# A change to a kernel

A Trainium2 kernel in raw Bass. Each change is traced through the code before it is run; then its result is given, and at the end why.

## The inputs

The reference program's inputs, by name, type and shape:

~~~text
x: float32 [625, 1024]
src: int32 [20625]
dst: int32 [20625]
edge_type_8: int32 [20625]
L0_gnn_weight: float32 [8, 1024, 1024]
L0_gnn_root: float32 [1024, 1024]
L0_gnn_bias: float32 [1024]
L0_gnn_w_gate: float32 [2048, 1024]
L0_gnn_b_gate: float32 [1024]
L0_ffn_weight_int8: int8 [1024, 1024]
L0_ffn_weight_scale: float32 [1024, 1]
L0_ffn_bias: float32 [1024]
L1_gnn_W: float32 [1024, 1024]
L1_gnn_b: float32 [1024]
L1_ffn_router_w: float32 [1024, 8]
L1_ffn_w1: float32 [8, 1024, 256]
L1_ffn_b1: float32 [8, 256]
L1_ffn_w2: float32 [8, 256, 1024]
L1_ffn_b2: float32 [8, 1024]
L1_ffn_sw1: float32 [1024, 256]
L1_ffn_sb1: float32 [256]
L1_ffn_sw2: float32 [256, 1024]
L1_ffn_sb2: float32 [1024]
~~~

## The kernel

This version passes the check below. Parts that the changes do not touch are left out, as marked.

~~~python
from contextlib import ExitStack
import numpy as np
import concourse.bass as bass
from concourse import mybir
F32 = mybir.dt.float32
F32R = mybir.dt.float32r
BF16 = mybir.dt.bfloat16
I32 = mybir.dt.int32
I8 = mybir.dt.int8
ALU = mybir.AluOpType
ACT = mybir.ActivationFunctionType
AX = mybir.AxisListType.X
N, D, R, E = 625, 1024, 8, 20625
P, C = 125, 5
NPAD = 626
# ... lines 16 to 18 left out
TG = 5
# ... lines 20 to 25 left out
HC = CAP // 2
# ... lines 27 to 30 left out
MAGIC = 12582912.0
# ... lines 32 to 42 left out
    def up(self, *events):
        self.n += self.step
        for ev in events:
            self.value_of[ev] = (self.sem, self.n)
        return self.sem, self.step
# ... lines 48 to 50 left out
    def wait_ge(self, sem, value):
        if self.had.get(id(sem), 0) < value:
            self.had[id(sem)] = value
            self.e.wait_ge(sem, value)
# ... lines 55 to 63 left out
class Banks:
# ... lines 65 to 67 left out
        self.turn, self.held, self.freed, self.of = 0, {}, [()] * NB, {}
    def take(self, name, *freed):
        while self.turn % NB in self.held.values():
            self.turn += 1
        b = self.turn % NB
        self.turn += 1
        self.held[name] = self.of[name] = b
        old = self.freed[b]
        self.freed[b] = freed or old
        return b, old
    def drop(self, *names):
        for name in names:
            del self.held[name]
def gnn_ffn_kernel(nc, x, src, dst, typ, w_root, w_rel, w_gate, w_gnn, w_e1, w_e2, w_s1, w_s2, w_int8,
# ... lines 82 to 90 left out
    with ExitStack() as ctx:
# ... lines 92 to 98 left out
        xq = sb("xq", [P, C, D], BF16, phx)
        xqT = sb("xqT", [128, 8, N], BF16, phx)
# ... lines 101 to 128 left out
        Uw = sb("U", [128, C, D], F32)
# ... lines 130 to 139 left out
        U, XL, BA, BB = Uw[0:P], XLw[0:P], BAw[0:P], BBw[0:P]
        ident = sb("ident", [128, 128], F32)
        identb = sb("identb", [128, 128], BF16)
# ... lines 143 to 152 left out
        qs = sb("qs", [P, 8], F32)
# ... lines 154 to 161 left out
        W8a = sb("W8a", [128, 4, D // 4], I32)
        ps = ctx.enter_context(nc.psum_tensor("ps", [128, NB, 512], F32))
# ... lines 164 to 192 left out
        uTh = sb("uTh", [128, 8, NPAD], F32R, ph3)
        uTl = sb("uTl", [128, 8, NPAD], F32R, ph3)
        sb("hole3", [P, 2 * C * D - 16 * NPAD], F32, ph3)
        X = sb("X", [P, C, D], F32, ph3)
        ph3.close()
        ph4 = ExitStack()
        sb("hole4", [128, 3 * C * D], F32, ph4)
        W8b = sb("W8b", [128, 4, D // 4], I32, ph4)
# ... lines 201 to 206 left out
        G = sb("G", [128, 2 * C, D], F32, ph6)
# ... lines 208 to 214 left out
        def count(name, step=1):
            counts.append(Count(ctx.enter_context(nc.semaphore(name)), value_of, step))
            return counts[-1]
        def at(*event):
            return value_of[event] if known else value_of.get(event, (None, 0))
        product = count("products_done")
        a_hi, v_lo = count("act_high_parts"), count("dve_low_parts")
        a_row, v_row, p_row = count("act_done"), count("dve_done"), count("pool_done")
        a_out, v_out = count("act_evicted"), count("dve_evicted")
# ... lines 224 to 246 left out
        banks = Banks()
# ... lines 248 to 266 left out
        for hf in range(2):
            for q in range(2):
                group(w_gate[hf * 4 + q], 128, *[("gate", hf, 4 * q + t) for t in range(4)])
# ... lines 270 to 281 left out
        G0, S1 = tile["gnn", 0, 0], tile["s1", 0]
# ... lines 283 to 285 left out
        def high_parts(e, on, to, split):
            for i in range(split[0], min(to, len(tiles))):
# ... lines 288 to 293 left out
                e.copy(h, s).then_inc(*a_hi.up(("hi", i)))
# ... lines 295 to 305 left out
        for a in range(0, NS * D // 128, 1526):
            n = min(1526, NS * D // 128 - a)
            zeros.append((xev[:, a:a + n], Z[:, 0:n]))
        zeros.append((eod[NS7:NS7 + 128, :], Z[:, 0:D]))
        x_stat = lambda k, c: (xTh[:, k, c * P:(c + 1) * P], xTl[:, k, c * P:(c + 1) * P])
        u_stat = lambda k, c: (uTh[:, k, c * P:(c + 1) * P], uTl[:, k, c * P:(c + 1) * P])
        hs_stat = lambda k, c: (hsh[:, k, c * P:(c + 1) * P], hsl[:, k, c * P:(c + 1) * P])
        h_part = lambda r, hf, c: hd[r, hf][:, c * 1024:(c + 1) * 1024]
        zx_place = lambda c, hf: stage[0:P, c // 2, c % 2 * 512:c % 2 * 512 + 512] if hf else He[:, c, :]
        adjacency = lambda r: accd[0:DUMMY, :].rearrange("(c p f) o -> p c (f o)", c=C, p=128)[:, :, r * N:(r + 1) * N]
        acr = [a[:].rearrange("p (c i) -> p c i", c=C) for a in acb]
        keep = [sm[:, 7, :], sm[:, 4, :]]
        whole, rest = whole_[:, 0:C, 0:N], rest_[:, 0:C, 0:N]
        part_of = lambda t, i, j: t[:, i, j * P:(j + 1) * P]
        pairs = [(i, j) for i in range(C) for j in range(i)]
        swaps = lambda c: [(i, j) for a, b in pairs[2 * c:2 * c + 2] for i, j in ((a, b), (b, a))] + [(c, c)]
        gathered = [Uw[:, i, :] for i in range(C)] + [G[:, i, :] for i in range(7, 10)] + [BAw[:], BBw[:]]
        own_order = [(0, 0), (1, 0), (0, 1), (1, 1), (2, 0), (2, 1), (3, 0), (3, 1), (4, 0), (4, 1)]
        xe_row = lambda n, j: (2 * (n % 2) + j, n * CAP + j * HC)
        own_tile = lambda j, hf: len(tiles) + 2 * j + hf
        def x_rows(e, to, c, landed, event):
            for r0, r1 in ((0, 128),) if c < C - 1 else ((0, 112), (112, P)):
                e.dma_start(to[r0:r1, c, :], x[c * P + r0:c * P + r1, :]).then_inc(*landed.up(*([event] if r1 >= P else [])))
        def expert_store(e, on, n):
            for j in range(2):
# ... lines 331 to 335 left out
        def sync(e, on):
            def load(g):
# ... lines 338 to 344 left out
                if name[0] == "gate" and g <= tiles[tile["gate", 0, 6]][0]:
# ... lines 346 to 363 left out
            for s in range(NHE):
                e.dma_start(Hp[P:128, s, :, :].bitcast(F32).rearrange("p a n -> p (a n)"), Z[0:128 - P, 0:D]).then_inc(*d_below.up(("rows below",)))
            e.dma_start(BBw[:], gbias.partition_broadcast(128)).then_inc(*d_bb.up(("gbias",)))
            on.wait_ge(*at("Z"))
            e.dma_start(Uw[P:128, C - 1, :], Z[0:128 - P, 0:D]).then_inc(*d_lane.up(("lanes of none",)))
# ... lines 369 to 381 left out
            for g in range(6, first("gate", 0, 0)):
# ... lines 383 to 390 left out
            for r in range(1, R):
# ... lines 392 to 399 left out
                if r in (3, 4):
                    load4("gate", 0, 4 * (r - 3))
            load4("gate", 1, 0)
# ... lines 403 to 405 left out
            load4("gate", 1, 4)
# ... lines 407 to 429 left out
            for c in range(C):
                for hf in range(2):
                    on.wait_ge(*at("y own", c, hf))
                    for rows in (slice(0, 112), slice(112, P)):
                        e.dma_start(out_v[rows, c, HALF[hf]], X[rows, c, HALF[hf]]).then_inc(*d_out.up(("out",)))
            on.wait_ge(*at("out"))
        def tensor(e, on):
            def turn(name, c, source, *ready):
                for q in range(2):
                    b, freed = banks.take((name, "turn", c, q), (name, "lo", c, q))
# ... lines 440 to 445 left out
                    ins.then_inc(*product.up((name, "turned", c, q)))
                    banks.drop((name, "turn", c, q))
            def three(b, i, stats, first, last):
                rows = tiles[i][2]
                mh, ml = rh[0:rows, i % RT, :], rl[0:rows, i % RT, :]
                sh, sl = stats
# ... lines 452 to 455 left out
            def by_tile(name, first, K, stat, freed, ready=(), also=None):
                took = [banks.take((*name, c), freed(c)) for c in range(C)]
                for k in range(K):
                    for c, (b, old) in enumerate(took):
# ... lines 460 to 463 left out
                        if k == K - 1:
                            ins.then_inc(*product.up((*name, c), *([("used", first + k)] if c == C - 1 else [])))
                        elif c == C - 1:
                            ins.then_inc(*product.up(("used", first + k)))
                    if also:
                        also(k)
                banks.drop(*[(*name, c) for c in range(C)])
            def by_chunk(name, first, K, stat, freed, ready, between, middle, lead=0):
                took = [banks.take((*name, c), freed(c)) for c in range(C)]
                for k in range(lead):
# ... lines 474 to 478 left out
                    ins.then_inc(*product.up(("used", first + k)))
                for c, (b, old) in enumerate(took):
                    for k in range(lead, K):
# ... lines 482 to 485 left out
                        if k == K - 1:
                            ins.then_inc(*product.up((*name, c), *([("used", first + k)] if c == C - 1 else [])))
                        elif c == C - 1:
                            ins.then_inc(*product.up(("used", first + k)))
# ... lines 490 to 492 left out
            def end_chunks(name):
                banks.drop(*[(*name, c) for c in range(C)])
            nothing = lambda c: None
            def keys_turned(k):
                if k == 1:
                    b, freed = banks.take(("keys",), ("key rows",))
# ... lines 499 to 502 left out
                    e.transpose(ps[:, b, 0:128], kc[:, 0:128], ident[:]).then_inc(*product.up())
                    e.transpose(ps[0:TILES - 128, b, 128:256], kc[:, 128:TILES], ident[:]).then_inc(*product.up(("keys turned",)))
                    banks.drop(("keys",))
            turn("n1", 0, U, ("n1", "norm", 0))
            for unit in range(R + 2):
                for hf in range(2):
                    freed = lambda c, unit=unit, hf=hf: ("u" if unit == 0 else "he", unit, c, hf) if unit else ("u", 0, c, hf)
                    first = unit_tile(unit, hf, 0)
                    if unit == 0 and hf == 0:
                        by_chunk(("unit", 0, 0), first, 8, x_stat, freed, lambda c: (("n1", "lo", c, 1),), nothing,
                                 lambda c: turn("n1", c + 1, U, ("n1", "norm", c + 1)) if c + 1 < C else None)
# ... lines 514 to 516 left out
            u_turn = lambda c: turn("un", c, U, ("u", R, c, 0), ("u", R, c, 1))
            a_stat = lambda r: lambda k, c: (Ar[:, r % 2, k, c * P:(c + 1) * P], None)
            def counts(r):
                b, freed = banks.take(("counts", r), ("numbers", r))
# ... lines 521 to 526 left out
                ins.then_inc(*product.up(("counts", r)))
                banks.drop(("counts", r))
            def most_turned(k):
                if k == 3:
                    b, freed = banks.take(("most",), ("most",))
# ... lines 532 to 534 left out
                    e.transpose(ps[0:1, b, 0:P], qs[:, 4:5], ident[0:P, 0:P]).then_inc(*product.up(("most turned",)))
                    banks.drop(("most",))
# ... lines 537 to 543 left out
                    if r == R - 2:
                        most_turned(k)
                freed = lambda hf: lambda c: ("u", r + 1, c, hf)
                by_tile(("spread", r, 0), tile["h", r, 0, 0], C, a_stat(r), freed(0), (("adj", r),), also)
                if r < R - 1:
                    by_tile(("spread", r, 1), tile["h", r, 1, 0], C, a_stat(r), freed(1), (("adj", r),), last_also)
            took = [banks.take(("many", i)) for i in range(7)]
            on.wait_ge(*at("flag"))
            with e.If(e.value_load(many[0:1, 0:1])):
# ... lines 553 to 562 stand in the diff
            for c in range(C):
                pair = [banks.take(("adj turn", c, v), ("at", c)) for v in range(2)]
                on.wait_ge(*at("self loops"))
                on.wait_ge(*at("degree"))
                for _, freed in pair:
                    for ev in freed:
                        on.wait_ge(*at(*ev))
                for n, (i, j) in enumerate(swaps(c)):
                    ins = e.transpose(ps[0:P, pair[n // 4][0], n % 4 * P:n % 4 * P + P], part_of(Atot, i, j), ident[0:P, 0:P])
                ins.then_inc(*product.up(("adj turned", c)))
                banks.drop(("adj turn", c, 0), ("adj turn", c, 1))
            b, freed = banks.take(("q max",), ("q max row",))
            on.wait_ge(*at("q max column"))
            for ev in freed:
                on.wait_ge(*at(*ev))
            e.transpose(ps[0:1, b, 0:P], qs[:, 0:1], ident[0:P, 0:P]).then_inc(*product.up(("q max turned",)))
            banks.drop(("q max",))
            b, freed = banks.take(("q all",), ("q scale",))
            on.wait_ge(*at("q max row"))
            for ev in freed:
                on.wait_ge(*at(*ev))
# ... lines 584 to 598 stand in the diff
            for c in range(C):
                if c + 2 < C:
# ... lines 601 to 611 stand in the diff
                if c > 1:
                    turn("n3", c - 2, U, ("n3", "norm", c - 2))
            by_chunk(("gnn", 0), G0, 8, u_stat, lambda c: ("g", c, 0), lambda c: (("n3", "lo", c, 1),),
                     lambda c: turn("n3", C - 2 + c, U, ("n3", "norm", C - 2 + c)) if c < 2 else None, nothing)
            end_chunks(("gnn", 0))
            by_chunk(("gnn", 1), tile["gnn", 1, 0], 8, u_stat, lambda c: ("g", c, 1), lambda c: (), nothing, nothing)
            end_chunks(("gnn", 1))
            took = [banks.take(("rest", c)) for c in range(C + 2)]
# ... lines 620 to 622 left out
            banks.drop(*[("rest", c) for c in range(C + 2)])
            for c in range(C):
                for hf in range(2):
                    b, freed = banks.take(("sum", c, hf), ("x3", c, hf))
# ... lines 627 to 634 left out
                    ins.then_inc(*product.up(("sum", c, hf), ("gnn end",)))
                    banks.drop(("sum", c, hf))
                    if hf == 1 and c > 1:
                        turn("n4", c - 2, U, ("n4", "norm", c - 2))
            def logits(v):
                v0, vn = HV[v]
                b, freed = banks.take(("logits", v), ("logits", v, "out"))
# ... lines 642 to 645 left out
                for k in range(8):
                    for n, (s, m) in enumerate(((rwh, uTh), (rwl, uTh), (rwh, uTl))):
                        ins = e.matmul(ps[0:8, b, 0:vn], s[:, k, :], m[:, k, v0:v0 + vn], start=k == 0 and n == 0, stop=k == 7 and n == 2)
                ins.then_inc(*product.up(("logits", v)))
                banks.drop(("logits", v))
            def expert_in(n, halves, i0, th, tl, ready, freed, closes, also=None):
                took = {(f, v): banks.take(("in", n, f, v), freed(f, v)) for f in range(2) for v in halves}
                for t4 in range(4):
                    mh, ml = rh[:, (i0 + t4) % RT, :], rl[:, (i0 + t4) % RT, :]
                    for (f, v), (b, old) in took.items():
# ... lines 656 to 659 left out
                        for kk in range(2):
                            k = 2 * t4 + kk
                            ws = slice(kk * 256 + f * 128, kk * 256 + (f + 1) * 128)
# ... lines 663 to 665 left out
                        ins.then_inc(*product.up(("in", n, f, v, t4), *done))
                    if also:
                        also(t4)
                banks.drop(*[("in", n, f, v) for f, v in took])
            def expert_turn(n):
                for j in range(2):
                    q, _ = xe_row(n, j)
                    for k4 in range(2):
                        b, freed = banks.take(("slots", n, j, k4), ("xel", n, j, k4))
# ... lines 675 to 680 left out
                        ins.then_inc(*product.up(("slots turned", n, j, k4)))
                        banks.drop(("slots", n, j, k4))
            def routed_in(n):
                expert_in(n, (0,), tile["e1", n, 0], xeh[:, n % 2], xel[:, n % 2], (("xel", n, 1, 1),), lambda f, v: ("hm", n, f, v), True)
            def routed_out(n):
                freed = (lambda j, hf: ("own low", j, hf)) if n == 7 else (lambda j, hf: ("eo", n, j, hf))
                took = {(j, hf): banks.take(("out", n, j, hf), freed(j, hf)) for hf in range(2) for j in range(2)}
                for hf in range(2):
                    for k in range(2):
                        i = tile["e2", n, hf, k]
                        mh, ml = rh[:, i % RT, :], rl[:, i % RT, :]
                        for j in range(2):
# ... lines 693 to 700 left out
                            ins.then_inc(*product.up(("out", n, j, hf, k), *([("used", i)] if j == 1 else [])))
                banks.drop(*[("out", n, j, hf) for j, hf in took])
            def second_biases(hf, chunks):
                for c in chunks:
                    b, freed = banks.take(("b2", c, hf), ("y b2", c, hf))
# ... lines 706 to 710 left out
                    e.matmul(ps[0:P, b, :], cT[:, c * P:(c + 1) * P], b2s[:, HALF[hf]], start=True, stop=True).then_inc(*product.up(("b2", c, hf)))
                    banks.drop(("b2", c, hf))
            logits(0)
            turn("n4", C - 2, U, ("n4", "norm", C - 2))
            turn("n4", C - 1, U, ("n4", "norm", C - 1))
            logits(1)
            b, freed = banks.take(("logits turn",), ("logits copied",))
# ... lines 718 to 723 left out
            ins.then_inc(*product.up(("logits turned",)))
            banks.drop(("logits turn",))
            def ranks(t4):
                if t4 == 2:
                    b, freed = banks.take(("rank",), ("ranks copied",))
# ... lines 729 to 734 left out
                    e.matmul(ps[0:P, b, 80:160], onesf[0:P, 0:P], m, start=True, stop=True).then_inc(*product.up(("ranks",)))
                    banks.drop(("rank",))
            shared = lambda v, closes: expert_in(8, (v,), S1, uTh, uTl, (("n4", "lo", C - 1, 1), ("pad again",)), lambda f, v: ("hm", 8, f, v), closes,
# ... lines 738 to 742 left out
            pair = [banks.take(("comb", v), ("cT half", v)) for v in range(2)]
# ... lines 744 to 749 left out
            ins.then_inc(*product.up(("comb turned",)))
            banks.drop(("comb", 0), ("comb", 1))
# ... lines 752 to 755 left out
            for n in range(6):
                routed_in(n + 1)
                expert_turn(n + 2)
                if n == 4:
                    trio = [banks.take(("s7", v), ("S7", v)) for v in range(3)]
# ... lines 761 to 768 left out
                    ins.then_inc(*product.up(("T7 turned",)))
# ... lines 770 to 776 left out
            def own(c, hf):
# ... lines 778 to 787 left out
                ins.then_inc(*product.up(("own", c, hf)))
            for c, hf in own_order:
                own(c, hf)
                banks.drop(("own", c, hf))
# ... lines 792 to 838 left out
        def scalar(e, on):
            split = [0]
            highs = lambda to: high_parts(e, on, to, split)
# ... lines 842 to 845 left out
            def norm(name, c, *ready):
# ... lines 847 to 849 left out
                e.activation(U[:, c, :], X[:, c, :], ACT.Identity, bias=sm[:, 2, c:c + 1], scale=sm[:, 3, c:c + 1]).then_inc(*a_row.up((name, "norm", c)))
            def turned(name, c, th, *over):
                for q in range(2):
                    b = banks.of[name, "turn", c, q]
                    on.wait_ge(*at(name, "turned", c, q))
                    for ev in over:
                        on.wait_ge(*at(*ev))
                    e.copy(th[:, 4 * q:4 * q + 4, c * P:(c + 1) * P], ps[:, b, 0:4 * P].rearrange("p (k n) -> p k n", k=4)).then_inc(
                        *a_out.up((name, "hi", c, q)))
# ... lines 859 to 868 left out
            def adjacency_copy(r):
# ... lines 870 to 878 left out
                e.copy(Ar[:, r % 2, :, :].rearrange("p c i -> p (c i)"), acb[r % 2][0:P, :]).then_inc(*a_row.up(("adj", r)))
# ... lines 880 to 883 left out
            highs(4)
            turned("n1", 0, xTh, ("pad",))
            root("n1", 1)
            highs(8)
            for c in range(C):
# ... lines 889 to 892 left out
                if c == 2:
                    highs(RT)
            g, s = 0, 0
            for unit in range(R + 2):
                for hf in range(2):
                    if unit or hf:
                        for k in range(8):
                            highs(unit_tile(unit, hf, k) + RT)
                            if unit == 0 and k == 2:
                                b = banks.of["keys",]
                                on.wait_ge(*at("keys turned"))
                                e.copy(krT[:, 0, :], ps[:, b, 0:128]).then_inc(*a_out.up())
                                e.copy(krT[0:TILES - 128, 1, :], ps[0:TILES - 128, b, 128:256]).then_inc(*a_out.up(("key rows",)))
# ... lines 906 to 914 left out
                    if unit and unit <= R:
                        for c in range(C):
# ... lines 917 to 920 left out
                            e.copy(Hp[0:P, (s + c) % NHE, 0, :], ps[0:P, banks.of["unit", unit, hf, c], :]).then_inc(*a_out.up(("he high", unit, c, hf)))
# ... lines 922 to 927 left out
            for hf in range(2):
                for c in range(C):
                    on.wait_ge(*at("he", R + 1, c, hf))
                    on.wait_ge(*at("unit", R + 1, 1, C - 1))
                    e.copy(ZX[:, c, HALF[hf]], zx_place(c, hf)).then_inc(*a_row.up(("zx copied", hf)))
            for r in range(R):
                if r + 1 < R:
                    adjacency_copy(r + 1)
                if 3 <= r <= 7:
# ... lines 937 to 939 left out
                    e.activation(XL[:, c, :], XL[:, c, :], ACT.Identity, bias=keep[0][:, c:c + 1], scale=sm[:, 3, c:c + 1]).then_inc(*a_row.up(("xn", c)))
            on.wait_ge(*at("degree"))
            e.activation(deg[:, 1, :], deg[:, 0, :], ACT.Sqrt).then_inc(*a_row.up(("degree root",)))
            highs(tile["gate", 0, 5])
            def x_plus_xn(c):
                on.wait_ge(*at("spread", R - 1, 1, C - 1))
                on.wait_ge(*at("xn", c))
                e.activation(X[:, c, :], XL[:, c, :], ACT.Identity, bias=mv[:, c, 0:1], scale=keep[1][:, c:c + 1]).then_inc(*a_row.up(("x plus xn", c)))
            over_u = (("flag",), ("counts", R - 1), ("spread", R - 2, 1, C - 1), ("total", R - 1))
# ... lines 949 to 966 stand in the diff
                    on.wait_ge(*at("w8"))
                    on.wait_ge(*at("x plus z", C - 1))
                    on.wait_ge(*at("z gap", C - 1))
                    e.copy(Wb[:, k, :], (W8a if k < 4 else W8b)[:, k % 4, :].bitcast(I8)).then_inc(*a_row.up(("wb", k)))
            int8_weights(*range(8))
            for c in range(C):
                root("n2", c)
                if c < C - 1:
                    norm("n2", c)
            for c in range(C):
                on.wait_ge(*at("adj turned", c))
                for n, (i, j) in enumerate(swaps(c)):
                    e.copy(part_of(AT, j, i), ps[0:P, banks.of["adj turn", c, n // 4], n % 4 * P:n % 4 * P + P]).then_inc(*a_out.up(("at", c)))
            def magic(c):
# ... lines 981 to 1003 stand in the diff
                    root("n3", c - 1)
                    norm("n3", c - 1)
                if c > 1:
                    turned("n3", c - 2, uTh)
            root("n3", C - 1)
            def g_high(c, hf):
                on.wait_ge(*at("g", c, hf))
                on.wait_ge(*at("inverse root"))
                on.wait_ge(*at("ffn", C - 1, 1))
                e.activation(gh[:, c, HALF[hf]], U[:, c, HALF[hf]], ACT.Copy, scale=deg[:, 3, c:c + 1]).then_inc(*a_row.up(("g high", c, hf)))
            turned("n3", C - 2, uTh)
            turned("n3", C - 1, uTh)
            highs(G0 + 18)
# ... lines 1017 to 1019 left out
            for c in range(C):
                if c > 1:
                    turned("n4", c - 2, uTh)
                root("n4", c)
                if c > 1:
                    highs(S1 + 2 + 2 * (c - 1))
                if c < C - 1:
                    norm("n4", c, ("g low", c, 0), ("g low", c, 1))
            def logits(v):
# ... lines 1029 to 1032 left out
                e.copy(lgT[:, v0:v0 + vv], ps[0:8, banks.of["logits", v], 0:vv]).then_inc(*a_out.up(("logits", v, "out")))
            def silu(n, v, o, *over):
                v0, vn = HV[v] if n == 8 else (0, CAP)
                for f in range(2):
# ... lines 1037 to 1040 left out
                    e.activation(o[:, f, v0:v0 + vn], ps[:, banks.of["in", n, f, v], 0:vn], ACT.Silu, bias=b1s[:, n, f:f + 1]).then_inc(
                        *a_out.up(("hm", n, f, v)))
            def slots(n):
                for j in range(2):
                    for k4 in range(2):
                        on.wait_ge(*at("slots turned", n, j, k4))
                        on.wait_ge(*(at("in", n - 2, 1, 0, 3) if n >= 2 else at("in", 8, 1, 1, 3)))
                        e.copy(xeh[:, n % 2, 4 * k4:4 * k4 + 4, j * HC:(j + 1) * HC],
                               ps[:, banks.of["slots", n, j, k4], 0:4 * HC].rearrange("p (k n) -> p k n", k=4)).then_inc(*a_out.up(("xeh", n, j, k4)))
            def routed_in(n):
                for t in range(4):
                    highs(tile["e1", n, t] + RT)
                silu(n, 0, hm[:, n % 2], ("out", n - 2, 1, 1, 1) if n >= 2 else ("gnn end",))
            def routed_out(n):
                for t in range(4):
                    highs(tile["e2", n, t // 2, t % 2] + RT)
                if n == 7:
                    for hf in range(2):
                        for j in range(2):
# ... lines 1060 to 1062 left out
                            e.copy(rh[0:HC, i % RT, :], ps[0:HC, banks.of["out", 7, j, hf], :]).then_inc(*a_out.up(("own high", j, hf)))
                    return
                for j, hf in ((0, 0), (0, 1), (1, 0), (1, 1)) if n < 6 else ((0, 0), (1, 0), (0, 1), (1, 1)):
# ... lines 1066 to 1071 left out
                    e.copy(EOs[:, m % 3, HALF[hf]], ps[0:HC, banks.of["out", n, j, hf], :]).then_inc(*a_out.up(("eo", n, j, hf)))
            logits(0)
            turned("n4", C - 2, uTh)
            turned("n4", C - 1, uTh)
            logits(1)
            on.wait_ge(*at("b2"))
            e.copy(b2s[:], EOs[0:K2, 0, :]).then_inc(*a_row.up(("b2 high",)))
            on.wait_ge(*at("centred"))
            e.activation(ga[2][:], ga[1][:], ACT.Exp).then_inc(*a_row.up(("exp",)))
            highs(S1 + RT)
            silu(8, 0, hsm, ("gnn end",))
            silu(8, 1, hsm, ("gnn end",))
            highs(S1 + RT + 4)
            on.wait_ge(*at("comb turned"))
            e.copy(cT[:, 0:4 * P], ps[0:K2, banks.of["comb", 0], 0:4 * P]).then_inc(*a_out.up(("cT half", 0)))
            e.copy(cT[:, 4 * P:N], ps[0:K2, banks.of["comb", 1], 0:P]).then_inc(*a_out.up(("cT half", 1), ("cT",)))
            highs(S1 + RT + 6)
# ... lines 1089 to 1091 left out
            for n in range(6):
                routed_in(n + 1)
                slots(n + 2)
                if n == 4:
# ... lines 1096 to 1098 left out
                    for j in range(2):
                        e.copy(S7[:, j, 0:4 * P], ps[0:HC, banks.of["s7", j], 0:4 * P]).then_inc(*a_out.up(("S7", j)))
                    e.copy(S7[:, :, 4 * P:N], ps[0:HC, banks.of["s7", 2], 0:2 * P].rearrange("p (j n) -> p j n", j=2)).then_inc(*a_out.up(("S7", 2)))
# ... lines 1102 to 1105 left out
        def vector(e, on):
            split = [0]
            lows = lambda to: low_parts(e, on, to, split)
            def stats(name, c, hf, source, *ready):
                for ev in ready:
                    on.wait_ge(*at(*ev))
                e.bn_stats(st[:, c, hf, :], source[:, c, HALF[hf]]).then_inc(*v_row.up((name, "stat", c, hf)))
# ... lines 1113 to 1134 left out
            def turned(name, c, th, tl):
                for q in range(2):
                    b = banks.of[name, "turn", c, q]
                    h, l = (t[:, 4 * q:4 * q + 4, c * P:(c + 1) * P] for t in (th, tl))
                    on.wait_ge(*at(name, "hi", c, q))
                    e.tensor_tensor(l, ps[:, b, 0:4 * P].rearrange("p (k n) -> p k n", k=4), h.bitcast(F32), ALU.subtract).then_inc(
                        *v_out.up((name, "lo", c, q)))
            def n1(c):
                stats("n1", c, 0, U, ("x", c))
                stats("n1", c, 1, U)
                begin("n1", c)
                finish("n1", c, U, False)
            def key_window(g):
                cols = slice(g * TG, (g + 1) * TG)
# ... lines 1149 to 1158 left out
                e.tensor_reduce(cnt[:, cols], EQ[:], AX, ALU.add).then_inc(*v_row.up(("cnt", g)))
                on.wait_ge(*at("kd"))
                on.wait_ge(*at("cnt", g))
                e.scalar_tensor_tensor(out=kd1[:, cols], in0=cnt[:, cols], scalar=EARLIER, in1=kd1[:, cols], op0=ALU.is_lt, op1=ALU.mult).then_inc(
                    *v_row.up(("kd first", g)))
                on.wait_ge(*at("kd first", g))
                e.tensor_tensor(idx[:, cols], kd1[:, cols], dum[:], ALU.add).then_inc(*v_row.up(("idx", g)))
            e.memset(epst[:], EPS).then_inc(*v_row.up())
            e.memset(magt[:], MAGIC).then_inc(*v_row.up(("eps",)))
# ... lines 1168 to 1174 left out
            lows(2)
            turned("n1", 0, xTh, xTl)
            lows(4)
            n1(1)
            lows(8)
            for c in range(C):
# ... lines 1181 to 1184 left out
                if c == 2:
                    lows(RT)
# ... lines 1187 to 1210 left out
            e.tensor_copy(identb[:], ident[:]).then_inc(*v_row.up(("identb",)))
# ... lines 1212 to 1214 left out
            for unit in range(R + 2):
                for hf in range(2):
                    if unit or hf:
                        for k in range(8):
                            lows(unit_tile(unit, hf, k) + RT)
# ... lines 1220 to 1266 left out
            for r in range(R):
# ... lines 1268 to 1273 left out
                for hf in range(2):
# ... lines 1275 to 1282 left out
                    if hf == 0 and r == R - 2:
# ... lines 1284 to 1287 left out
                        e.tensor_reduce(qs[:, 4:5], sm[:, 5, :], AX, ALU.max).then_inc(*v_row.up(("most of each",)))
                    if hf == 0 and r + 1 < R:
                        add_total(r + 1)
                    if hf == 0 and r == R - 2:
                        on.wait_ge(*at("most turned"))
                        e.tensor_reduce(qs[0:1, 5:6], ps[0:1, banks.of["most",], 0:P], AX, ALU.max).then_inc(*v_out.up(("most",)))
                        on.wait_ge(*at("most"))
                        e.tensor_scalar(many[:], qs[0:1, 5:6], 4095.0, None, ALU.is_gt).then_inc(*v_row.up(("flag",)))
            def inverse_degrees():
                on.wait_ge(*at("degree root"))
                e.reciprocal(deg[:, 2, :], deg[:, 1, :]).then_inc(*v_row.up(("inverse",)))
                on.wait_ge(*at("inverse"))
                e.tensor_tensor(deg[:, 1, :], deg[:, 2, :], deg[:, 2, :], ALU.mult).then_inc(*v_row.up(("inverse 1",)))
                on.wait_ge(*at("inverse 1"))
                e.tensor_tensor(deg[:, 1, :], deg[:, 1, :], deg[:, 0, :], ALU.mult).then_inc(*v_row.up(("inverse 2",)))
                on.wait_ge(*at("inverse 2"))
                e.tensor_scalar(deg[:, 1, :], deg[:, 1, :], -0.5, 1.5, ALU.mult, ALU.add).then_inc(*v_row.up(("inverse 3",)))
                on.wait_ge(*at("inverse 3"))
                e.tensor_tensor(deg[:, 3, :], deg[:, 2, :], deg[:, 1, :], ALU.mult).then_inc(*v_row.up(("inverse root",)))
            def gap(c):
                on.wait_ge(*at("tanh", c))
                on.wait_ge(*at("xn", c))
                e.tensor_tensor(U[:, c, :], U[:, c, :], XL[:, c, :], ALU.subtract).then_inc(*v_row.up(("gap", c)))
            def z_out(c):
                on.wait_ge(*at("gate", 0, c))
                on.wait_ge(*at("zx copied", 0))
                e.tensor_tensor(ZX[:, c, HALF[0]], ps[0:P, banks.of["gate", 0, c], :], ZX[:, c, HALF[0]], ALU.add).then_inc(*v_out.up(("z", 0, c)))
# ... lines 1315 to 1350 stand in the diff
                e.tensor_tensor(U[:, c, HALF[1]], ps[0:P, banks.of["gate", 1, c], :], U[:, c, HALF[1]], ALU.mult).then_inc(*v_out.up(("z", 1, c)))
                on.wait_ge(*at("z", 1, c))
# ... lines 1353 to 1360 stand in the diff
                finish("n2", c, X, c < C - 1)
            row_max(C - 1)
            on.wait_ge(*at("row max", C - 1))
            e.tensor_reduce(qs[:, 0:1], sm[:, 4, :], AX, ALU.max).then_inc(*v_row.up(("q max column",)))
            on.wait_ge(*at("q max turned"))
            e.tensor_reduce(qs[0:1, 1:2], ps[0:1, banks.of["q max",], 0:P], AX, ALU.max).then_inc(*v_out.up(("q max row",)))
            on.wait_ge(*at("q max everywhere"))
            e.tensor_scalar(qs[:, 2:3], ps[0:P, banks.of["q all",], 0:1], 1.0 / 127.0, EPS, ALU.mult, ALU.max).then_inc(*v_out.up(("q scale",)))
# ... lines 1369 to 1381 stand in the diff
                begin("n3", c)
# ... lines 1383 to 1398 stand in the diff
                on.wait_ge(*at("ffn scaled", C - 1, hf))
                on.wait_ge(*at("x plus fbias", C - 1))
                e.tensor_tensor(X[:, C - 1, HALF[hf]], X[:, C - 1, HALF[hf]], U[:, C - 1, HALF[hf]], ALU.add).then_inc(*v_row.up(("x2", C - 1, hf)))
            normalise(C - 1)
            lows(G0 + 10)
            def g_out(c, hf):
                on.wait_ge(*at("gnn", hf, c))
                on.wait_ge(*at("nbias"))
# ... lines 1407 to 1412 left out
            turned("n3", C - 2, uTh, uTl)
            turned("n3", C - 1, uTh, uTl)
            lows(G0 + 18)
# ... lines 1416 to 1421 left out
            for c in range(C):
                for hf in range(2):
                    on.wait_ge(*at("sum", c, hf))
                    on.wait_ge(*at("inverse root"))
                    e.scalar_tensor_tensor(out=X[:, c, HALF[hf]], in0=ps[0:P, banks.of["sum", c, hf], :], scalar=deg[:, 3, c:c + 1], in1=X[:, c, HALF[hf]],
                                           op0=ALU.mult, op1=ALU.add).then_inc(*v_out.up(("x3", c, hf)))
                    stats("n4", c, hf, X, ("x3", c, hf))
                    if hf == 1 and c > 1:
                        turned("n4", c - 2, uTh, uTl)
                begin("n4", c)
                finish("n4", c, X, c < C - 1, ("g low", c, 0), ("g low", c, 1))
            lows(S1 + 4)
            turned("n4", C - 2, uTh, uTl)
            turned("n4", C - 1, uTh, uTl)
            lows(S1 + 6)
# ... lines 1437 to 1440 left out
            e.tensor_copy(ga[0][:], ps[0:P, banks.of["logits turn",], 0:40].rearrange("p (c n) -> p c n", c=C)).then_inc(*v_out.up(("logits copied",)))
# ... lines 1442 to 1450 left out
            e.reciprocal(gs[:, 2, :], gs[:, 1, :]).then_inc(*v_row.up(("exp inverse",)))
            on.wait_ge(*at("exp inverse"))
# ... lines 1453 to 1467 left out
            e.tensor_tensor(ga[5][:], ga[3][:], MK[:, 0, :, :], ALU.mult).then_inc(*v_row.up(("gate 1",)))
            on.wait_ge(*at("gate 1"))
# ... lines 1470 to 1481 left out
            lows(S1 + RT)
# ... lines 1483 to 1551 left out
            lows(S1 + RT + 4)
            for c in range(C):
                on.wait_ge(*at("p7"))
                on.wait_ge(*at("slot numbers"))
                for cc in range(C):
                    on.wait_ge(*at("x plus fbias", cc))
# ... lines 1558 to 1565 left out
            def second_biases(hf, chunks):
                for c in chunks:
                    on.wait_ge(*at("b2", c, hf))
                    on.wait_ge(*at("y shared", c, hf))
                    e.tensor_tensor(X[:, c, HALF[hf]], X[:, c, HALF[hf]], ps[0:P, banks.of["b2", c, hf], :], ALU.add).then_inc(*v_out.up(("y b2", c, hf)))
            def slots(n):
                for j in range(2):
                    for k4 in range(2):
                        ks, cols = slice(4 * k4, 4 * k4 + 4), slice(j * HC, (j + 1) * HC)
                        on.wait_ge(*at("xeh", n, j, k4))
                        e.tensor_tensor(xel[:, n % 2, ks, cols], ps[:, banks.of["slots", n, j, k4], 0:4 * HC].rearrange("p (k n) -> p k n", k=4),
                                        xeh[:, n % 2, ks, cols].bitcast(F32), ALU.subtract).then_inc(*v_out.up(("xel", n, j, k4)))
# ... lines 1578 to 1671 left out
        def pool(e, on):
# ... lines 1673 to 1708 left out
            for c in range(C):
                on.wait_ge(*at("gap", c))
                on.wait_ge(*at("zx copied", 1))
                e.tensor_tensor(ZX[:, c, HALF[1]], ZX[:, c, HALF[1]], U[:, c, HALF[1]], ALU.mult).then_inc(*p_row.up(("zx gap", c)))
                on.wait_ge(*at("zx gap", c))
                on.wait_ge(*at("x plus xn", c))
                e.tensor_tensor(X[:, c, HALF[1]], X[:, c, HALF[1]], ZX[:, c, HALF[1]], ALU.add).then_inc(*p_row.up(("x plus z", c)))
            for c in range(C):
                on.wait_ge(*at("z gap", c))
                on.wait_ge(*at("x plus xn", c))
                e.tensor_tensor(X[:, c, HALF[0]], X[:, c, HALF[0]], U[:, c, HALF[0]], ALU.add).then_inc(*p_row.up(("x1", c, 0)))
            for c in range(C):
                on.wait_ge(*at("n2", "norm", c))
                on.wait_ge(*at("fbias"))
                e.tensor_tensor(X[:, c, :], X[:, c, :], BB[:], ALU.add).then_inc(*p_row.up(("x plus fbias", c)))
            for c in range(C - 1):
                for hf in range(2):
                    on.wait_ge(*at("ffn scaled", c, hf))
                    on.wait_ge(*at("x plus fbias", c))
                    e.tensor_tensor(X[:, c, HALF[hf]], X[:, c, HALF[hf]], U[:, c, HALF[hf]], ALU.add).then_inc(*p_row.up(("x2", c, hf)))
# ... lines 1729 to 1829 left out
    def up(w):
        return w.reshape(-1, 8, 128, 256).transpose(0, 2, 1, 3).reshape(-1, 128, 2048)
# ... lines 1832 to 1862 left out
~~~

## The check

Each version is built for the chip and then run in the instruction-level simulator with its race detector on. The run must end, and the outputs must be finite and agree with the reference within bounds. A version can fail by a data race, a semaphore race, a deadlock, NaN or inf, wrong values, a read of memory that it has not written, or a refusal by the build. The simulator fills memory that was never written with NaN and refuses most reads of bytes that still belong to an earlier tile.

## Change 1, to the kernel above

~~~diff
--- before.py
+++ after.py
@@ -553,10 +553,10 @@
                 many_products(e, Waiter(e), [ev for _, freed in took for ev in freed])
             banks.drop(*[("many", i) for i in range(7)])
             by_chunk(("spread", R - 1, 1), tile["h", R - 1, 1, 0], C, a_stat(R - 1), lambda c: ("u", R, c, 1), lambda c: (("adj", R - 1),),
-                     lambda c: u_turn(c - 1) if c else None, nothing)
+                     lambda c: u_turn(c - 2) if c > 1 else None, nothing)
             end_chunks(("spread", R - 1, 1))
             by_chunk(("gate", 0), tile["gate", 0, 0], 8, u_stat, lambda c: ("z", 0, c), lambda c: (("un", "lo", c, 1),),
-                     lambda c: u_turn(C - 1) if c == 0 else None, nothing)
+                     lambda c: u_turn(C - 2 + c) if c < 2 else None, nothing)
             end_chunks(("gate", 0))
             by_chunk(("gate", 1), tile["gate", 1, 0], 8, u_stat, lambda c: ("z", 1, c), lambda c: (), nothing, nothing, 2)
             end_chunks(("gate", 1))
@@ -584,15 +584,16 @@
             e.matmul(ps[0:P, b, 0:1], onesf[0:1, 0:P], qs[0:1, 1:2], start=True, stop=True).then_inc(*product.up(("q max everywhere",)))
             banks.drop(("q all",))
             def quantised(c):
-                b, freed = banks.take(("q", c), ("q turned", c))
+                b, freed = banks.take(("q", c), ("q turned", c, 1))
                 pb = ps[:, b, :].bitcast(BF16)
-                on.wait_ge(*at("q", c))
                 on.wait_ge(*at("identb"))
                 for ev in freed:
                     on.wait_ge(*at(*ev))
-                for k in range(8):
-                    ins = e.transpose(pb[:, k * 128:k * 128 + P], xq[:, c, k * 128:(k + 1) * 128], identb[0:P, 0:P])
-                ins.then_inc(*product.up(("q turn", c)))
+                for h in range(2):
+                    on.wait_ge(*at("q", c, h))
+                    for k in range(4 * h, 4 * h + 4):
+                        ins = e.transpose(pb[:, k * 128:k * 128 + P], xq[:, c, k * 128:(k + 1) * 128], identb[0:P, 0:P])
+                    ins.then_inc(*product.up(("q turn", c, h)))
                 banks.drop(("q", c))
             quantised(0)
             quantised(1)
@@ -601,11 +602,11 @@
                     quantised(c + 2)
                 for hf in range(2):
                     b, freed = banks.take(("ffn", c, hf), ("ffn scaled", c, hf))
-                    on.wait_ge(*at("q turned", c))
                     on.wait_ge(*at("wb", 7))
                     for ev in freed:
                         on.wait_ge(*at(*ev))
                     for k in range(8):
+                        on.wait_ge(*at("q turned", c, 1 if c or k > 3 else 0))
                         ins = e.matmul(ps[0:P, b, :], xqT[:, k, c * P:(c + 1) * P], Wb[:, k, HALF[hf]], start=k == 0, stop=k == 7)
                     ins.then_inc(*product.up(("ffn", c, hf)))
                     banks.drop(("ffn", c, hf))
@@ -949,18 +950,21 @@
             def tanh(c):
                 on.wait_ge(*at("un", "turned", c, 1))
                 e.activation(U[:, c, :], U[:, c, :], ACT.Tanh).then_inc(*a_row.up(("tanh", c)))
-            for c in range(1, C):
-                turned("un", c - 1, uTh, *over_u)
-                tanh(c - 1)
+            for c in range(C - 2):
+                turned("un", c, uTh, *over_u)
+                tanh(c)
             highs(tile["gate", 0, 0] + RT)
+            x_plus_xn(0)
+            x_plus_xn(1)
+            turned("un", C - 2, uTh, *over_u)
+            tanh(C - 2)
+            x_plus_xn(2)
+            x_plus_xn(3)
+            turned("un", C - 1, uTh, *over_u)
+            tanh(C - 1)
+            x_plus_xn(C - 1)
             on.wait_ge(*at("small"))
             e.copy(rwh[:], rw[:]).then_inc(*a_row.up(("router high",)))
-            x_plus_xn(0)
-            x_plus_xn(1)
-            turned("un", C - 1, uTh, *over_u)
-            tanh(C - 1)
-            for c in range(2, C):
-                x_plus_xn(c)
             highs(tile["gate", 1, 0] + RT)
             def int8_weights(*ks):
                 for k in ks:
@@ -981,23 +985,22 @@
                 on.wait_ge(*at("q inverse"))
                 on.wait_ge(*at("row max", c))
                 e.activation(U[:, c, :], U[:, c, :], ACT.Identity, bias=magt[:, 0:1], scale=qs[:, 3:4]).then_inc(*a_row.up(("q magic", c)))
-            def quantised(c):
+            def quantised(c, ks=slice(0, 8), h=1):
                 pb = ps[:, banks.of["q", c], :].bitcast(BF16)
-                on.wait_ge(*at("q turn", c))
+                on.wait_ge(*at("q turn", c, h))
                 on.wait_ge(*at("gap", C - 1))
-                e.copy(xqT[:, :, c * P:(c + 1) * P], pb.rearrange("p (k n) -> p k n", k=8)[:, :, 0:P]).then_inc(*a_out.up(("q turned", c)))
+                e.copy(xqT[:, ks, c * P:(c + 1) * P], pb.rearrange("p (k n) -> p k n", k=8)[:, ks, 0:P]).then_inc(*a_out.up(("q turned", c, h)))
             magic(1)
+            quantised(0, slice(0, 4), 0)
+            quantised(0, slice(4, 8), 1)
             magic(3)
-            quantised(0)
+            quantised(1)
             magic(4)
-            quantised(1)
             highs(G0 + 6)
             pads("pad again", (uTh, uTl), ACT.Copy, ("x1", C - 1, 0), ("x1", C - 1, 1))
             for c in range(C):
                 if c + 2 < C:
                     quantised(c + 2)
-                if c == 0:
-                    highs(G0 + 8)
                 if c == 3:
                     highs(G0 + 10)
                 if c:
@@ -1315,36 +1318,45 @@
                 on.wait_ge(*at("z", 0, c))
                 on.wait_ge(*at("gap", c))
                 e.tensor_tensor(U[:, c, HALF[0]], ZX[:, c, HALF[0]], U[:, c, HALF[0]], ALU.mult).then_inc(*v_row.up(("z gap", c)))
-            inverse_degrees()
             on.wait_ge(*at("flag"))
             with e.If(e.value_load(many[0:1, 0:1])):
                 many_vector(e, Waiter(e))
-            lows(tile["gate", 0, 5])
             for c in range(C):
                 on.wait_ge(*at("spread", R - 1, 1, c))
                 on.wait_ge(*at("rc", R - 1))
                 on.wait_ge(*at("u", R - 1, c, 1))
                 e.scalar_tensor_tensor(out=U[:, c, HALF[1]], in0=ps[0:P, banks.of["spread", R - 1, 1, c], :], scalar=rc[:, R - 1, c:c + 1],
                                        in1=U[:, c, HALF[1]], op0=ALU.mult, op1=ALU.add).then_inc(*v_out.up(("u", R, c, 1)))
-                if c:
-                    turned("un", c - 1, uTh, uTl)
+                if c == 0:
+                    lows(tile["gate", 0, 3])
+                if c == 1:
+                    lows(tile["gate", 0, 5])
                 if c > 1:
-                    gap(c - 2)
+                    turned("un", c - 2, uTh, uTl)
+                if c > 2:
+                    gap(c - 3)
             lows(tile["gate", 0, 0] + RT)
+            gap(C - 3)
+            z_out(0)
+            turned("un", C - 2, uTh, uTl)
+            gap(C - 2)
+            inverse_degrees()
+            z_out(1)
+            turned("un", C - 1, uTh, uTl)
+            gap(C - 1)
+            z_out(2)
             on.wait_ge(*at("router high"))
             e.tensor_tensor(rwl[:], rw[:], rwh[:].bitcast(F32), ALU.subtract).then_inc(*v_row.up(("router low",)))
-            gap(C - 2)
-            z_out(0)
-            turned("un", C - 1, uTh, uTl)
-            gap(C - 1)
-            for c in range(1, C):
-                z_out(c)
+            z_out(3)
+            stats("n2", 0, 0, X, ("x1", 0, 0))
+            stats("n2", 1, 0, X, ("x1", 1, 0))
+            z_out(4)
             lows(tile["gate", 1, 0] + RT)
             def row_max(c):
                 on.wait_ge(*at("n2", "norm", c))
                 e.tensor_reduce(sm[:, 4, c:c + 1], U[:, c, :], AX, ALU.max, apply_absolute_value=True).then_inc(*v_row.up(("row max", c)))
-            stats("n2", 0, 0, X, ("x1", 0, 0))
-            stats("n2", 1, 0, X, ("x1", 1, 0))
+            for c in range(2, C):
+                stats("n2", c, 0, X, ("x1", c, 0))
             for c in range(C):
                 on.wait_ge(*at("gate", 1, c))
                 on.wait_ge(*at("gap", c))
@@ -1353,8 +1365,6 @@
                 on.wait_ge(*at("x plus z", c))
                 e.tensor_tensor(X[:, c, HALF[1]], X[:, c, HALF[1]], U[:, c, HALF[1]], ALU.add).then_inc(*v_row.up(("x1", c, 1)))
                 stats("n2", c, 1, X, ("x1", c, 1))
-                if c + 2 < C:
-                    stats("n2", c + 2, 0, X, ("x1", c + 2, 0))
                 begin("n2", c)
                 if c:
                     row_max(c - 1)
@@ -1369,13 +1379,16 @@
             on.wait_ge(*at("q scale"))
             e.reciprocal(qs[:, 3:4], qs[:, 2:3]).then_inc(*v_row.up(("q inverse",)))
             for c in range(C):
-                if c in (0, 2):
-                    on.wait_ge(*at("q inverse"))
-                    e.tensor_scalar(U[:, c, :], U[:, c, :], qs[:, 3:4], MAGIC, ALU.mult, ALU.add).then_inc(*v_row.up(("q magic", c)))
-                on.wait_ge(*at("q magic", c))
-                on.wait_ge(*at("x plus z", C - 1))
-                on.wait_ge(*at("x plus xn", C - 1))
-                e.tensor_scalar(xq[:, c, :], U[:, c, :], -MAGIC, 127.0, ALU.add, ALU.min).then_inc(*v_row.up(("q", c)))
+                halves = [slice(0, 512), slice(512, D)] if c == 0 else [slice(0, D)]
+                for cols in halves:
+                    if c in (0, 2):
+                        on.wait_ge(*at("q inverse"))
+                        e.tensor_scalar(U[:, c, cols], U[:, c, cols], qs[:, 3:4], MAGIC, ALU.mult, ALU.add).then_inc(*v_row.up(("q magic", c)))
+                    on.wait_ge(*at("q magic", c))
+                    on.wait_ge(*at("x plus z", C - 1))
+                    on.wait_ge(*at("x plus xn", C - 1))
+                    e.tensor_scalar(xq[:, c, cols], U[:, c, cols], -MAGIC, 127.0, ALU.add, ALU.min).then_inc(
+                        *v_row.up(*([("q", c, 0)] if cols.start == 0 else []), *([("q", c, 1)] if cols.stop == D else [])))
             def normalise(c):
                 for hf in range(2):
                     stats("n3", c, hf, X, ("x2", c, hf))
@@ -1383,16 +1396,14 @@
                 finish("n3", c, X, c < C - 1)
             lows(G0 + 6)
             for c in range(C):
+                if c:
+                    normalise(c - 1)
                 for hf in range(2):
                     on.wait_ge(*at("ffn", c, hf))
                     on.wait_ge(*at("wscale"))
                     on.wait_ge(*at("q magic", c))
                     e.scalar_tensor_tensor(out=U[:, c, HALF[hf]], in0=ps[0:P, banks.of["ffn", c, hf], :], scalar=qs[:, 2:3], in1=BA[:, HALF[hf]],
                                            op0=ALU.mult, op1=ALU.mult).then_inc(*v_out.up(("ffn scaled", c, hf)))
-                if c == 0:
-                    lows(G0 + 8)
-                if c:
-                    normalise(c - 1)
                 if c > 1:
                     turned("n3", c - 2, uTh, uTl)
             for hf in range(2):
~~~

### Trace

1. The diff, hunk by hunk.
 - Tensor, spread/gate: `u_turn` runs two chunks behind instead of one; turns 3 and 4 move into gate half 0. Touches the turn banks and `uTh`/`uTl`.
 - Tensor `quantised`: eight bf16 transposes into one bank split 4+4, with `("q turn", c, h)` on each part.
 - Tensor ffn: the wait on `q turned` moves into the k loop.
 - Scalar: `turned`/`tanh`, `x_plus_xn` and router high reordered.
 - Scalar `quantised`: takes `ks` and `h`; chunk 0 is copied in two parts; `highs(G0 + 8)` removed.
 - Vector: `inverse_degrees`, `lows`, `gap`, `z_out` and n2 stats reordered.
 - Vector: q magic and `xq` of chunk 0 done in two 512-column halves.
 - Vector: `normalise(c - 1)` moves ahead of the ffn scaling; `lows(G0 + 8)` removed.

2. Lagged turns: can a cycle form? Spread c=2 gives `u_turn(0)`, c=3 gives 1, c=4 gives 2; gate c=0 gives 3, c=1 gives 4. Vector runs `turned` 0, 1, 2 in its loop, with gaps 0 and 1, then gap(2). Scalar runs `turned`/`tanh` 0, 1, 2 before `highs(tile["gate", 0, 0] + RT)`. Vector's z_out(0) needs gate chunk 0, which needs un lo 0. `turned` 3 follows. z_out(1) needs gate chunk 1 and un lo 1, both before turn 4. Gate chunk 3 needs un lo 3, already written when z_out(3) waits. The body of `by_chunk` is partly left out, but the old schedule also put z_out(0) ahead of the turn issued after chunk 0. The order is acyclic.

3. Scalar side: x_plus_xn(0) waits for `("spread", R - 1, 1, C - 1)`, issued before gate half 0, and for xn. It does not wait for later work on its own queue. x_plus_xn(4) follows tanh(4), whose turn is issued after gate chunk 1. The pool's first loop needs gap(4) and x plus xn(4), both reached without its output. Vector's new early `stats("n2", 0, 0, ...)` waits on `x1 0 0`. That needs the pool loop to finish and z gap 0, whose z_out(0) lies ahead of the stat. `x1 1 0` needs z_out(1), also ahead. Router high follows x_plus_xn(4) and depends on nothing after the stat. Closed.

4. Moved lows: `lows(tile["gate", 0, 3])` at c=0 and `(0, 5)` at c=1 need high parts, and scalar issues `highs(tile["gate", 0, 5])` before its tanh work. The low-part body is left out. Each target is no larger than before and comes later. `inverse_degrees()` follows the If block; its `("inverse root",)` is read by g_high and the sum, both much later. The removed G0+8 steps leave the G0+10 steps, which cover the same tiles before the gnn products. Closed.

5. Vector on chunk 0: `("q magic", 0)` is raised twice. Could the first half wait for the second half's value? `up` stores `self.value_of[ev] = (self.sem, self.n)` as it is called, and `at` reads `value_of[event]`. `count` hands that same dictionary over. With values n and n+1, the first half's wait follows the first `up`, so it reads n; the later wait reads n+1. The lines that run the passes are left out. On the printed lines this does not block.

6. Event names: for c ≥ 1, `cols` is 0:1024, so `("q", c, 0)` and `("q", c, 1)` are raised together; tensor waits for each. For c ≥ 1 scalar waits for `("q turn", c, 1)`, with default `ks` 0:8, and raises `("q turned", c, 1)`. Tensor's bank release and ffn use that name. For c=0 the ffn waits `("q turned", 0, 0)` for k 0..3 and `("q turned", 0, 1)` for k 4..7. The xqT bytes read at each k are written by then. Names and data agree.

7. The bank of chunk 0: `pb = ps[:, b, :].bitcast(BF16)` is 512 fp32, or 1024 bf16, one 2 KiB bank. Transpose k writes bytes 256k to 256k+249. Part 0 occupies bytes 0..1023 and part 1 bytes 1024..2047 of the same bank, on all four quadrants. Does anything keep scalar's read of part 0 apart from tensor's write of part 1?
 - Tensor: wait `("q", 0, 0)`, transposes k=0..3, `ins.then_inc(... ("q turn", 0, 0))`, wait `("q", 0, 1)`, transposes k=4..7.
 - Scalar: `magic(1)`, then `quantised(0, slice(0, 4), 0)` waits `("q turn", 0, 0)` and gap(4), and copies from that bank.
 - `("q", 0, 1)` comes from vector, which waits for its own magic and old events. It never waits for `("q turned", 0, 0)`. Tensor does not wait for it there either.
 So the copy and the second four transposes have no order in either direction.

8. Do disjoint bytes make this safe? The Trainium skill's PSUM page says a TensorE write and a ScalarE read on one bank and 32-partition quadrant at once collide even at disjoint columns. It says to guard PSUM by bank and quadrant, not by address. Both sides use all four quadrants, partitions 0..124 against 0..127. The bytes do not save it.

9. Can the two really meet? Vector makes half 0 and half 1 of `xq` from two 512-element operations each. Scalar starts `magic(1)` on 1024 elements from the same `q inverse`. The activation page's rate puts that near 1 µs. It then reads 500 elements, roughly 0.6 µs, in the span where vector's fourth operation releases the last four transposes. Overlap is plausible, and the missing edge does not depend on timing.

10. Other chunks: for c ≥ 1 scalar waits for the second `q turn`, after all eight transposes, so no reader is active. Chunk 0's second copy also waits for part 1. The bank is reused only after `("q turned", c, 1)`, which follows part 0 on scalar's queue. Only the first copy of chunk 0 is exposed.

11. `normalise(c - 1)` before the ffn scaling: it needs `x2` of chunk c-1, whose ffn scaling was issued in the previous trip; pool then adds. Tensor's ffn chunk c needs banks freed by earlier events, not by this scaling. Closed.

12. Weighing: the reorderings close and step 5 does not block on the printed lines. The fault is the unordered ScalarE read and TensorE write in one PSUM bank at chunk 0. Values would likely come out right if the two missed each other, but the race detector is expected to report the bank conflict first.

Verdict before the run: it fails with a data race (chance of passing: 12 in 100).

### Result

The version failed with a data race.

~~~text
PsumBankConflict: PSUM bank conflict (core 0): PE WRITE(ps) and the earlier Activation READ(ps) both use PSUM bank 3, partitions 0-31, and nothing orders them: the earlier instruction is Activation instruction #484 and engine PE is only synchronized with Activation instructions through #472.
Prior Instruction I-10784 : ACT TensorCopy wait:S[products_done]>=447 out=[dt.bfloat16@xqT_set:[[5000, 128], [625, 4], [1, 125]]] in=[dt.bfloat16@ps_set+3072:[[8192, 128], [128, 4], [1, 125]]]  update:S[act_evicted]++1
Current Instruction I-5275 :  PE Matmult wait:S[dve_done]>=443 out=[dt.bfloat16@ps_set+3584:[[8192, 128], [1, 125]]] in=[dt.bfloat16@identb_set:[[128, 125], [1, 125]], dt.bfloat16@xq_set+512:[[5120, 125], [1, 128]]] start_tensor_calc=True stop_tensor_calc=True is_transpose=True tile_size=(128, 128) tile_position=(0, 0) 
~~~

## Trying a fix

Step 7 found it. The Activation READ at `ps_set+3072` is the copy of part 0; the PE WRITE at 3584, 512 bf16 further in bank 3, is transpose k=4, waiting only for `dve_done`. Tensor needs `("q turned", 0, 0)` before part 1; other chunks have no part-0 copy.

~~~diff
--- before.py
+++ after.py
@@ -592,4 +592,6 @@
                 for h in range(2):
                     on.wait_ge(*at("q", c, h))
+                    if c == 0 and h == 1:
+                        on.wait_ge(*at("q turned", 0, 0))
                     for k in range(4 * h, 4 * h + 4):
                         ins = e.transpose(pb[:, k * 128:k * 128 + P], xq[:, c, k * 128:(k + 1) * 128], identb[0:P, 0:P])
~~~

The copy of part 0 now completes before transpose k=4 writes its bank. It needs only `("q turn", 0, 0)`, raised before the new wait, `gap(C - 1)` and `magic(1)`, so no cycle forms. Vector's second half still overlaps the first turn and copy. No bank or byte is added. The remaining risk is a later fault behind this one, chiefly in the moved `normalise(c - 1)` or the dropped G0+8 steps; both look closed. Chance of passing: 87 in 100.

The patched version passed the check.

The run confirms that `on.wait_ge(*at("q turned", 0, 0))` closes the reported conflict, and that neither a cycle nor a second fault follows in the check; the patched version was not run on a chip. The patch cures the fault: tensor waits until scalar has read the bank. It gives up the overlap of that copy with part 1's transposes. The halves on vector and the two-part copy remain, and no other printed place needs mending.

## Why change 1 failed

The rule that decides the case is that two engines using one PSUM bank and 32-partition quadrant must be ordered, even at disjoint bytes. It comes from the Trainium skill's PSUM page.

Before the change, all eight transposes preceded the single `q turn`, so no transpose of that chunk was left to write the bank once its reader was released, and the bank's next user waited for `q turned`.

By the same page, an actual overlap on a chip raises `PSUM_COLLISION` and mostly gives the reader wrong data; whether these two overlap there was not run.

The trace in hindsight. The forecast of the trace was right, and by the real cause. Steps 7 and 8 decided it, and the finding holds.

Step 8 is false where it says "partitions 0..124 against 0..127": each transpose takes 125 partitions of `xq` to 128 output partitions, and the message prints 128 on both sides, so it is 0..127 against 0..127. Both cover all four quadrants, so the conclusion stands. Step 7's byte range, 256k to 256k+249, is that of the access pattern; a chip's transpose of 2-byte elements writes whole 4-byte words, so with 125 elements it also zeroes bytes 256k+250 and 256k+251. They lie in the same bank and nothing reads them, so the finding is unaffected.

Step 5 gives the second value as n+1, which is false: the `("q", 0, 0)` of the first half is also counted on `v_row` between the two `("q magic", 0)`, so the values are n and n+2. The order of each `up` and its wait, on which the step rests, is unaffected. Step 1 is inexact where it says that turns 3 and 4 move into gate half 0: turn 4 was already there, after chunk 0, and only moves to after chunk 1.

Steps 2, 4 and 5 rested partly on left-out lines (`by_chunk`, the low parts, the build passes). The patched version keeps every reordering of steps 2 to 4 and 11 and still raises `("q magic", 0)` twice, so its pass supports all of these steps' conclusions for the check, though no run tested any of them alone.

To carry over. When one producer signal on a PSUM bank is split so that a reader on another engine can start early, check that the producer's remaining writes go to another bank or to other quadrants, or are ordered with that read; disjoint columns do not make the overlap safe.
